# A change to a kernel

A Trainium2 kernel in raw Bass. Each change is traced through the code before it is run; then its result is given, and at the end why.

## The inputs

From the reference program:

~~~python
kernel_name = 'mk_conv_attn_hybrid_d2_conv_nchw256_r4_12e807'
~~~

The reference program's inputs, by name, type and shape:

~~~text
x: float32 [4, 64, 16, 16]
L0_conv_w1: float32 [16, 64]
L0_conv_gamma: float32 [16]
L0_conv_beta: float32 [16]
L0_conv_mean: float32 [16]
L0_conv_var: float32 [16]
L0_conv_w2: float32 [196, 16]
L0_conv_b2: float32 [196]
L0_conv_wp: float32 [64, 64]
L1_attn_Wq: float32 [64, 512]
L1_attn_Wk: float32 [64, 512]
L1_attn_Wv: float32 [64, 512]
L1_attn_Wo: float32 [512, 64]
L1_ffn_Wr: float32 [64, 8]
L1_ffn_br: float32 [8]
L1_ffn_W1: float32 [8, 64, 128]
L1_ffn_b1: float32 [8, 128]
L1_ffn_W2: float32 [8, 128, 64]
L1_ffn_b2: float32 [8, 64]
L1_ffn_gamma: float32 [64]
L1_ffn_beta: float32 [64]
~~~

## The kernel

This version passes the check below. Parts that the changes do not touch are left out, as marked.

~~~python
from contextlib import ExitStack
import concourse.bass as bass
from concourse import mybir
F32 = mybir.dt.float32
BF16 = mybir.dt.bfloat16
U32 = mybir.dt.uint32
ALU = mybir.AluOpType
ACT = mybir.ActivationFunctionType
AX = mybir.AxisListType
P = 128
B, C, H, W = 4, 64, 16, 16
HW = H * W
BH = B // 2
TOK = P
NS = HW // TOK
NT = BH * NS * 2
NQ = BH * NS
K = 7
PAD = K // 2
GC = 16
G = C // GC
CR = C // 4
QUAD = 32
GPAIR = QUAD // GC
HP = H // 2
WINR = K + 1
TAP0 = 2 * W - 1
TAPS = TAP0 + P + 1
EDGES = [*range(PAD), *range(W - PAD, W)]
YBLK = 4
WB = W // YBLK
YROWS = [(1, 1), (1, 2), (1, 3), None, (2, 1), (2, 2), (3, 1)]
PART1, PART2, PART3 = slice(0, 4 * CR), slice(4 * CR, 6 * CR), slice(6 * CR, 7 * CR)
BIAS0 = 7 * CR
GRP = C // 2
HEADS = 8
EXP = 8
FF = 128
TOPK = 2
CAPACITY = -(-B * HW * 5 // (4 * EXP))
EPS = 1e-5
BANK = 512
NBANK = 8
F_BN, F_MASK, F_W1, F_PICK = 0, 4, 6, 6 + 2 * CR
F_GROUP = F_PICK + 4 * CR
F_END = F_GROUP + P
C_ID, C_BLK, C_MEAN = 0, P, 2 * P
C_ROW = C_MEAN + 1
C_HALF = C_ROW + C
C_SIGN = C_HALF + B
C_OFFS = C_SIGN + B * TOPK
C_OWN = C_OFFS + B * TOPK
C_END = C_OWN + 2 * GPAIR
HH = HEADS // 2
VC = C + 1
ROW0 = 2 * HEADS * BH
B2COL = 300
WARM = {"start": 7, "stats": 2, "bands": 1, "norm1": 1, "gram": 1,
        "values": 1, "m": 2, "output": 2, "norm2": 1,
        "logits": 2, "choice": 2}
CHUNKS = [
    ("gn0", "V"), ("gn1", "V"), ("y", "A"), ("x0", "A"), ("ys0", "V"), ("ys1", "V"), ("ys2", "A"), ("ys3", "A"), ("x1", "A"),
    ("w0", "V"), ("w1", "V"), ("w2", "A"), ("w3", "A"), ("w4", "V"), ("w5", "A"), ("w6", "V"), ("w7", "A"), ("x2", "A"), ("x3", "A"),
    ("t0", "O"), ("t1", "O"), ("t2", "O"), ("t3", "O"), ("d0", "A"), ("d1", "V"), ("d2", "A"), ("d3", "V"),
    ("gram", "V"), ("gq00", "V"), ("gq01", "V"), ("gq10", "A"), ("gq11", "A"), ("a00", "V"), ("a01", "V"), ("a10", "V"), ("a11", "V"),
    ("avar", "A"), ("rows", "A"), ("eT", "A"), ("o0", "O"), ("v00", "V"), ("v01", "V"), ("v10", "V"), ("v11", "V"),
    ("o1", "O"), ("o2", "O"), ("o3", "O"), ("m", "V"),
    ("fsum", "V"), ("fT", "A"), ("logits", "V"), ("loads", "V"), ("u0", "O"), ("u1", "O"), ("u2", "O"), ("u3", "O"),
    ("h00", "A"), ("h01", "A"), ("h10", "A"), ("h11", "A"), ("gates", "V"), ("h20", "A"), ("h21", "A"), ("h30", "A"), ("h31", "A"),
    ("y0", "V"), ("y1", "V"),
]
INDEX = {name: j for j, (name, _) in enumerate(CHUNKS)}
SHARED = {"m": "v00", "gates": "h00", "h20": "h00", "h21": "h01", "h30": "h10", "h31": "h11", "y0": "h00", "y1": "h01"}
UNCOUNTED = ("t0", "t1", "t2", "t3", "o0", "o1", "o2", "o3", "rows", "eT", "u0", "u1", "u2", "u3")
WRITTEN = {name: sum(1 for other, _ in CHUNKS[:j + 1] if other not in UNCOUNTED) for j, (name, _) in enumerate(CHUNKS)}
def homes():
    home, earlier, last, ring = {}, {}, {}, 0
    for name, _ in CHUNKS:
        if name in SHARED:
            home[name] = home[SHARED[name]]
        else:
            home[name] = ring
            ring = (ring + 1) % NBANK
        earlier[name] = last.get(home[name])
        last[home[name]] = name
    return home, earlier
HOME, EARLIER = homes()
FIRST = [(t, k, l) for t in range(BH) for k in range(TOPK) for l in range(2)]
def reads_until(j):
    return sum(1 for _, r in CHUNKS[:j + 1] if r == CHUNKS[j][1])
def build(nc, d, out):
    with ExitStack() as ctx:
        def sb(name, shape, dt=F32):
            return ctx.enter_context(nc.sbuf_tensor(name, shape, dt))
        def sem(name):
            return ctx.enter_context(nc.semaphore(name))
# ... lines 97 to 99 left out
        front = sb("front", [P, F_END])
# ... lines 101 to 122 left out
        cen = sb("cen", [P, P])
        wpm = sb("wpm", [P, 1])
        wpc = sb("wpc", [P, GPAIR, 2, C])
        wq = sb("wq", [P, HEADS * C])
        wk = sb("wk", [P, HEADS, C])
        wvT = sb("wvT", [P, HEADS, VC])
        wo = sb("wo", [P, HH, C])
        wr = sb("wr", [P, EXP])
        br = sb("br", [1, EXP])
        fw1 = sb("fw1", [P, EXP, FF])
        fw2 = sb("fw2", [P, EXP, C])
# ... lines 134 to 139 left out
        xg = sb("xg", [P, 2 * HW])
# ... lines 141 to 181 left out
        fT = sb("fT", [P, BH, HW])
# ... lines 183 to 192 left out
        w1s = sb("w1s", [P, BH, TOPK, FF])
        w2s = sb("w2s", [P, B, TOPK, C])
        b1s = sb("b1s", [P, B, TOPK])
# ... lines 196 to 208 left out
        ps = ctx.enter_context(nc.psum_tensor("ps", [P, NBANK, BANK], F32))
        def bank(name):
            return ps[:, HOME[name], :]
        written = sem("psum_written")
        read_v = sem("psum_read_by_vector")
        read_a = sem("psum_read_by_scalar")
        read_o = sem("psum_sums_read_by_scalar")
        v_seq = sem("vector_steps")
        dma = {k: sem("loaded_" + k) for k in ("const", "x", "xg", "front", "w2", "wp", "wq", "wk", "wv", "wo", "wr", "w_ffn", "fb1", "fb2", "gamma", "beta", "br", "cen")}
        stored = sem("stored")
        const = {k: sem("made_" + k) for k in ("rsq", "taps", "m", "xp", "ones", "eps", "zeros", "bias_rows")}
        made = {k: sem("done_" + k) for k in (
            "taps", "e", "wqs", "wks", "wqm", "wkm", "wqc", "wkc", "prob", "f", "gate", "w1s", "w1s_g", "w2s", "w2s_g", "b1s", "b1s_g", "w2_means", "w2_centred", "b2_centred", "bias_columns", "bias_columns_g", "bias_scaled", "bias_sums", "spread_of", "residual", "ffn_columns", "n_squares", "ffn", "w2c_g", "bn_std", "e_g", "e_nb", "attn_in", "f_g",
            "e_rs", "f_rs", "f_nb", "attn_out", "e_var", "e_std", "f_var", "f_std", "n_std", "n_rs", "result",
            "tap_parts", "score_deviations_inverted", "row_sums_inverted", "values_weighted", "group_variances", "group_deviations", "projection_means", "projection_centred", "squares_summed", "input_stats", "input_variances", "input_roots", "e_inverse",
# ... lines 224 to 228 left out
        block = ctx.enter_context(nc.Block())
        def wait_chunk(eng, name):
            eng.wait_ge(written, WRITTEN[name])
        def wait_read(eng, name):
            j = INDEX[name]
            eng.wait_ge({"V": read_v, "A": read_a, "O": read_o}[CHUNKS[j][1]], reads_until(j))
        def involution_reads(eng, copy, names, read):
            for name in names:
                wait_chunk(eng, name)
                src = bank(name)
                i = int(name[1:])
                if name[0] == "x":
                    t_, q = divmod(4 * i, HP)
                    copy(xw[:, t_, q:q + 4, :], src).then_inc(read, 1)
                else:
                    g, w0 = i % G, 8 * (i // G)
                    copy(wt[:, :, :, :, :, g, w0:w0 + 8].rearrange("p l t q r w -> p (l t q) r w"),
                         src.rearrange("p (w r q) -> p q r w", w=8, r=2)).then_inc(read, 1)
        def spread_read(eng, copy, half, read):
            wait_chunk(eng, f"ys{2 * half + 1}")
            two = HOME[f"ys{2 * half}"]
            copy(yc[0:BIAS0, 8 * half:8 * half + 8, :, :, :].rearrange("p (j w) r l q -> p j (w r l q)", j=2),
                 ps[0:BIAS0, two:two + 2, 0:HW]).then_inc(read, 2)
        def read_product(eng, copy, i, read):
            wait_chunk(eng, f"d{i}")
            copy(dsb[:, i, :, :].rearrange("p g (h w) -> p g h w", h=8),
                 bank(f"d{i}")[:, 0:2 * P].rearrange("p (h g w) -> p g h w", h=8, g=GPAIR)).then_inc(read, 1)
        def choice(eng, b):
            return nc.values_load_multi_w_load_instructions(
                pick[b:b + 1, :], engines=[eng.engine], min_val=0, max_val=EXP - 1,
                skip_runtime_bounds_check_because="pick keeps the low three bits only, so it is below EXP")[1]
        def first_layer(eng, b, copied, bias):
            t_, l = divmod(b, 2)
            r = slice(l * C, (l + 1) * C)
            mine = choice(eng, b)
            for k in range(TOPK):
                eng.tensor_copy(w1s[r, t_, k, :].unsqueeze(1), fw1[r, bass.ds(mine[k], 1), :]).then_inc(copied, 1)
            if l:
                eng.wait_ge(copied, TOPK * (t_ + 1))
            for k in range(TOPK):
                eng.tensor_copy(b1s[:, b, k:k + 1], fb1T[:, bass.ds(mine[k], 1)]).then_inc(bias, 1)
            return mine
        def second_layer(eng, b, mine, scaled):
            for k in range(TOPK):
                eng.tensor_scalar(w2s[:, b, k, :].unsqueeze(1), fw2[:, bass.ds(mine[k], 1), :], gate[:, b, k:k + 1], None, ALU.mult).then_inc(scaled, 1)
        def edge_taps(copy, v, done):
            w = EDGES[v - 1]
            lo, hi = max(0, PAD - w), min(K, W + PAD - w)
            at = TAP0 - PAD
            dst = taps[:, :, v, at:at + K * W].rearrange("p g (i j) -> p g i j", j=W)[:, :, :, lo:hi]
            copy(dst, w2c[:, :, :, lo:hi]).then_inc(done, 1)
        def high_half(ap):
            return ap.bitcast(BF16).rearrange("p (n two) -> p n two", two=2)[:, :, 1]
        @block.sync
        def _(sp):
            sp.dma_start(front[:, :], d["front"]).then_inc(dma["front"], 16)
            sp.dma_start(w2r[:, :], d["w2r"]).then_inc(dma["w2"], 16)
            sp.dma_start(x[:, :, :], d["x"].rearrange("(t u) c h w -> (u c) t (h w)", t=BH)).then_inc(dma["x"], 16)
            sp.dma_start(wpg[:, :, :, :], d["wpg"]).then_inc(dma["wp"], 16)
            sp.dma_start(cen[:, :], d["cen"]).then_inc(dma["cen"], 16)
            for l in range(2):
                sp.dma_start(wq[l * C:(l + 1) * C, :], d["L1_attn_Wq"]).then_inc(dma["wq"], 16)
            for l in range(2):
                sp.dma_start(wk[l * C:(l + 1) * C, :, :], d["L1_attn_Wk"].rearrange("c (h e) -> c h e", h=HEADS)).then_inc(dma["wk"], 16)
            sp.wait_ge(made["attn_in"], 1)
            sp.dma_start(wvT[:, :, :], d["wvT"]).then_inc(dma["wv"], 16)
            sp.dma_start(fb1T[:, :], d["b1T"]).then_inc(dma["fb1"], 16)
            sp.dma_start(wo[:, :, :], d["wo"]).then_inc(dma["wo"], 16)
            for l in range(2):
                sp.dma_start(gcol[l * C:(l + 1) * C, :], d["L1_ffn_gamma"].rearrange("(c o) -> c o", o=1)).then_inc(dma["gamma"], 16)
            sp.dma_start(betas[:, :, :], d["betas"]).then_inc(dma["beta"], 16)
            sp.dma_start(b2T[:, :], d["b2T"]).then_inc(dma["fb2"], 16)
            for l in range(2):
                sp.dma_start(fw1[l * C:(l + 1) * C, :, :], d["L1_ffn_W1"].rearrange("e c f -> c e f")).then_inc(dma["w_ffn"], 16)
            sp.dma_start(fw2[:, :, :], d["L1_ffn_W2"].rearrange("e f j -> f e j")).then_inc(dma["w_ffn"], 16)
            for i in range(NQ):
                sp.wait_ge(made["result"], i + 1)
                sp.dma_start(out[i // NS, i % NS], res[:, 2 * i:2 * i + 2, :]).then_inc(stored, 16)
            sp.wait_ge(stored, 16 * NQ)
        @block.gpsimd
        def _(pool):
            def zero(ap, name):
                return pool.memset(ap, 0.0).then_inc(const[name], 1)
            zero(xp[:, :, 0:PAD, :], "xp")
            zero(xp[:, :, PAD + H:, :], "xp")
            zero(taps[:, 0:G // 2, :, :], "taps")
            for l in range(2):
                pool.dma_start(wr[l * C:(l + 1) * C, :], d["L1_ffn_Wr"]).then_inc(dma["wr"], 16)
            pool.dma_start(br[:, :], d["L1_ffn_br"].rearrange("(o e) -> o e", o=1)).then_inc(dma["br"], 16)
            pool.wait_ge(made["tap_parts"], 1)
            pool.wait_ge(const["taps"], 2)
            for v in (1, 2, 5):
                edge_taps(pool.tensor_copy, v, made["taps"])
# ... lines 322 to 325 left out
            pool.wait_ge(made["wkm"], 1)
            pool.tensor_tensor(wk[:, :, :], wk[:, :, :], wkm[:, :].unsqueeze(2).to_broadcast([P, HEADS, C]), ALU.subtract).then_inc(made["wkc"], 1)
            pool.wait_ge(made["wqs"], 1)
            pool.tensor_scalar(wqm[:, :], wqs[:, :], 1.0 / C, None, ALU.mult).then_inc(made["wqm"], 1)
# ... lines 330 to 340 left out
            pool.wait_ge(made["input_roots"], 1)
            pool.tensor_tensor(e[:, :, :], ts[:, :, :], norms["e"][2][:, :].unsqueeze(2).to_broadcast([P, NT, C]), ALU.mult).then_inc(made["e"], 1)
            pool.wait_ge(dma["const"], 16)
            pool.tensor_copy(spread_of[:, 0, :], ident).then_inc(made["spread_of"], 1)
            pool.wait_ge(dma["gamma"], 32)
            pool.tensor_scalar(spread_of[:, 1, :], ident, gcol[:, 0:1], None, ALU.mult).then_inc(made["spread_of"], 1)
            pool.wait_ge(dma["w_ffn"], 48)
            pool.wait_ge(made["w2_means"], 1)
            pool.tensor_scalar(w2m[:, :], w2m[:, :], 1.0 / C, None, ALU.mult).then_inc(made["w2_means"], 1)
            pool.wait_ge(made["w2_means"], 2)
            pool.tensor_tensor(fw2[:, :, :], fw2[:, :, :], w2m[:, :].unsqueeze(2).to_broadcast([P, EXP, C]), ALU.subtract).then_inc(made["w2_centred"], 1)
            pool.wait_ge(dma["beta"], 16)
            wait_read(pool, "o3")
            pool.tensor_tensor(t2b[:, :, :].rearrange("p (i l) c -> p i (l c)", l=2), t2[:, :, :].rearrange("p (i l) c -> p i (l c)", l=2),
                               betas[:, :, :].rearrange("p l c -> p (l c)").unsqueeze(1).to_broadcast([P, NQ, P]), ALU.add).then_inc(made["residual"], 1)
            pool.wait_ge(dma["fb1"], 16)
            pool.wait_ge(made["w2_centred"], 1)
            pool.wait_ge(made["residual"], 1)
            pool.wait_ge(made["b2_centred"], 1)
            pool.wait_ge(made["choice"], 1)
            chosen = {}
            for i, b in enumerate((1, 3)):
                chosen[b] = first_layer(pool, b, made["w1s_g"], made["b1s_g"])
                pool.wait_ge(made["b1s_g"], TOPK * (i + 1))
            for i, b in enumerate((1, 3)):
                for k in range(TOPK):
                    pool.tensor_copy(w2c_g[:, i, k, :].unsqueeze(1), fw2[:, bass.ds(chosen[b][k], 1), :]).then_inc(made["w2c_g"], 1)
            pool.wait_ge(made["w2c_g"], 2 * TOPK)
            for i, b in enumerate((1, 3)):
                for k in range(TOPK):
                    pool.tensor_copy(b2g[C:, i, k:k + 1], b2c[C:, bass.ds(chosen[b][k], 1)]).then_inc(made["bias_columns_g"], 1)
        @block.scalar
        def _(act):
            act.dma_start(xg[:, :], d["x"].rearrange("b (g r) h w -> (b g) (r h w)", r=2)).then_inc(dma["xg"], 16)
            act.dma_start(consts[:, :], d["consts"]).then_inc(dma["const"], 16)
            act.preload_act_table(ACT.Sqrt)
            def copy(dst, src):
                return act.activation(dst, src, ACT.Copy)
            def root(k, i):
                _, mv, sd, _ = norms[k]
                act.wait_ge(made[k + "_var"], i + 1)
                act.activation(sd[:, 2 * i:2 * i + 2], mv[:, 2 * i:2 * i + 2, 1], ACT.Sqrt, bias=eps[:, :]).then_inc(made[k + "_std"], 1)
            def apply(k, dst, src, i):
                _, _, sd, nb = norms[k]
                j = 2 * i + 1
                act.wait_ge(made[k + "_nb"], i + 1)
                act.activation(dst[:, j, :], src[:, j, :], ACT.Identity, scale=sd[:, j:j + 1], bias=nb[:, i:i + 1]).then_inc(made[k + "_g"], 1)
            def center_input(i):
                act.wait_ge(made["squares_summed" if i % 2 == 0 else "input_stats"], i // 2 + 1)
                copy(t[:, 2 * i:2 * i + 2, :], bank(f"t{i}")[:, 0:P]).then_inc(read_o, 1)
            def sum_squares(i):
                act.wait_ge(made["attn_in"], i + 1)
                for j in (2 * i, 2 * i + 1):
                    ins = act.activation(tq[:, j, :], bank(f"t{i}")[:, (j - 2 * i) * C:(j - 2 * i + 1) * C], ACT.Square, accum_out=ss[:, j:j + 1])
                ins.then_inc(made["squares_summed"], 1)
            def scale_input(i, j):
                act.wait_ge(made["e_inverse"], i + 1)
                act.activation(ts[:, j, :], t[:, j, :], ACT.Copy, scale=evr[:, j:j + 1]).then_inc(made["scaled_by_scalar"], 1)
            def read_output(i):
                act.wait_ge(made["attn_out"], i + 1)
                copy(t2[:, 2 * i:2 * i + 2, :], bank(f"o{i}")[:, 0:P]).then_inc(read_o, 1)
            act.wait_ge(const["eps"], 1)
            act.wait_ge(dma["front"], 16)
            act.activation(bn_t[:, 0:1], bnv[:, 3:4], ACT.Sqrt, bias=eps[:, :]).then_inc(made["bn_std"], 1)
            act.wait_ge(made["channel_moments"], 1)
            act.activation(gd[:, 0:1], gmv[:, 1:2], ACT.Sqrt, bias=eps[:, :]).then_inc(made["group_deviations"], 1)
            act.wait_ge(dma["w2"], 16)
            copy(w2a[:, :], w2r[:, :]).then_inc(made["w2_first"], 1)
            act.wait_ge(made["w2_rest"], 1)
# ... lines 410 to 503 left out
        def _(dve):
            steps = [0]
            def mark(ins):
                steps[0] += 1
                ins.then_inc(v_seq, 1)
            def after_mark():
                dve.wait_ge(v_seq, steps[0])
            def link(ins):
                mark(ins)
                after_mark()
            def newton(cases):
                for r, _, tmp in cases:
                    ins = dve.tensor_tensor(tmp, r, r, ALU.mult)
                link(ins)
                for _, v, tmp in cases:
                    ins = dve.scalar_tensor_tensor(tmp, tmp, -0.5, v, ALU.mult, ALU.mult)
                link(ins)
                for r, _, tmp in cases:
                    ins = dve.scalar_tensor_tensor(r, tmp, 1.5, r, ALU.add, ALU.mult)
                link(ins)
            counted = {}
            def stats(k, src, i):
                for j in (2 * i, 2 * i + 1):
                    ins = dve.bn_stats(norms[k][0][:, j, :], src[:, j, :])
                mark(ins)
                counted[k, i] = steps[0]
            def moments(k, i):
                st, mv, _, _ = norms[k]
                dve.wait_ge(v_seq, counted[k, i])
                dve.bn_aggr(mv[:, 2 * i, :], st[:, 2 * i, :])
                dve.bn_aggr(mv[:, 2 * i + 1, :], st[:, 2 * i + 1, :]).then_inc(made[k + "_var"], 1)
            def invert(k, i):
                sd = norms[k][2][:, 2 * i:2 * i + 2]
                dve.wait_ge(made[k + "_std"], i + 1)
                dve.reciprocal(sd, sd).then_inc(made[k + "_rs"], 1)
            def shift(k, i):
                _, mv, sd, nb = norms[k]
                j = 2 * i + 1
                dve.wait_ge(made[k + "_var"], i + 1)
                dve.wait_ge(made[k + "_rs"], i + 1)
                dve.scalar_tensor_tensor(nb[:, i:i + 1], mv[:, j, 0:1], -1.0, sd[:, j:j + 1], ALU.mult, ALU.mult).then_inc(made[k + "_nb"], 1)
            def apply(k, dst, src, i, tiles=1):
                _, mv, sd, _ = norms[k]
                dve.wait_ge(made[k + "_var"], i + 1)
                dve.wait_ge(made[k + "_rs"], i + 1)
                for j in range(2 * i, 2 * i + tiles):
                    ins = dve.tensor_scalar(dst[:, j, :], src[:, j, :], mv[:, j, 0:1], sd[:, j:j + 1], ALU.subtract, ALU.mult)
                ins.then_inc(made[k], 1)
# ... lines 552 to 578 left out
            def normalise(i):
                wait_chunk(dve, f"gn{i}")
                dve.tensor_scalar(xp[:, i, PAD:PAD + H, :], x[:, i, :].rearrange("p (h w) -> p h w", h=H),
                                  bank(f"gn{i}")[:, 0:1], bank(f"gn{i}")[:, 1:2], ALU.subtract, ALU.mult).then_inc(read_v, 1)
# ... lines 583 to 612 left out
            def input_stats(i):
                dve.wait_ge(made["attn_in"], i + 1)
                for j in (2 * i, 2 * i + 1):
                    ins = dve.bn_stats(norms["e"][0][:, j, :], bank(f"t{i}")[:, (j - 2 * i) * C:(j - 2 * i + 1) * C])
                ins.then_inc(made["input_stats"], 1)
            def input_moments(i):
                st, mv, _, _ = norms["e"]
                dve.wait_ge(made["input_stats"], i // 2 + 1)
                dve.bn_aggr(mv[:, 2 * i, :], st[:, 2 * i, :])
                dve.bn_aggr(mv[:, 2 * i + 1, :], st[:, 2 * i + 1, :]).then_inc(made["e_var"], 1)
            def input_variance(i):
                if i % 2 == 0:
                    dve.wait_ge(made["squares_summed"], i // 2 + 1)
                    ins = dve.tensor_scalar(ev[:, 2 * i:2 * i + 2], ss[:, 2 * i:2 * i + 2], 1.0 / C, EPS, ALU.mult, ALU.add)
                else:
                    dve.wait_ge(made["e_var"], i // 2 + 1)
                    ins = dve.tensor_scalar(ev[:, 2 * i:2 * i + 2], norms["e"][1][:, 2 * i:2 * i + 2, 1], EPS, None, ALU.add)
                ins.then_inc(made["input_variances"], 1)
            def input_inverse(i):
                dve.wait_ge(made["input_variances"], i + 1)
                dve.reciprocal(evr[:, 2 * i:2 * i + 2], ev[:, 2 * i:2 * i + 2]).then_inc(made["e_inverse"], 1)
            def input_scale(i):
                j = 2 * i
                wait_read(dve, f"t{i}")
                dve.wait_ge(made["e_inverse"], i + 1)
                dve.tensor_tensor(ts[:, j:j + 2, :], t[:, j:j + 2, :], evr[:, j:j + 2].unsqueeze(2).to_broadcast([P, 2, C]), ALU.mult).then_inc(made["scaled_by_vector"], 1)
# ... lines 639 to 672 left out
                two = HOME[f"v{i}0"]
                src = ps[:, two:two + 2, 0:HH * VC].rearrange("p l (k c) -> p l k c", c=VC)
                dve.reciprocal(rsum[:, i, :, :], src[:, :, :, C]).then_inc(made["row_sums_inverted"], 1)
                dve.wait_ge(made["row_sums_inverted"], i + 1)
                dve.tensor_tensor(pv[:, i, :, :, :, :].rearrange("p l k t c -> p l (k t) c"), src[:, :, :, 0:C],
                                  rsum[:, i, :, :].unsqueeze(3).to_broadcast([P, 2, HH, C]), ALU.mult).then_inc(read_v, 2)
            dve.wait_ge(dma["w_ffn"], 48)
            dve.reduce_sum(w2m[:, :], fw2[:, :, :], AX.X).then_inc(made["w2_means"], 1)
            dve.wait_ge(const["m"], 1)
            wait_chunk(dve, "m")
            dve.tensor_copy(m[0:C, :, 0, :], bank("m")[0:C, BANK - BH * C:].rearrange("p (t j) -> p t j", t=BH)).then_inc(read_v, 1)
            dve.wait_ge(made["m_read_by_scalar"], 1)
            dve.tensor_copy(b2c[:, :], bank("m")[:, B2COL:B2COL + EXP]).then_inc(made["b2_centred"], 1)
            for step, i in (stats, 0), (stats, 1), (moments, 0), (stats, 2), (moments, 1), (stats, 3), (invert, 0), (moments, 2), (shift, 0), \
                    (invert, 1), (moments, 3), (apply, 0), (shift, 1), (invert, 2), (apply, 1), (shift, 2), (invert, 3), (apply, 2), (shift, 3), (apply, 3):
# ... lines 688 to 692 left out
                else:
                    step("f", i)
            wait_chunk(dve, "fsum")
            dve.tensor_tensor(fsm[:, :].rearrange("p (t l) -> p t l", l=2), bank("fsum")[:, 0:BH].unsqueeze(2).to_broadcast([P, BH, 2]),
                              half_of.rearrange("p (t l) -> p t l", l=2), ALU.mult).then_inc(read_v, 1)
            wait_chunk(dve, "logits")
            dve.tensor_reduce(rs[:, 0:1], bank("logits")[0:B, 0:EXP], AX.X, ALU.max, negate=True).then_inc(read_v, 1)
            dve.wait_ge(made["exp_first"], 1)
            dve.reciprocal(rs[:, 2:3], rs[:, 1:2]).then_inc(made["row_sum_inverted"], 1)
            wait_chunk(dve, "loads")
            dve.tensor_scalar(rsc[:, :], bank("loads")[0:B, 0:EXP], float(HW) / CAPACITY, 1.0, ALU.mult, ALU.max).then_inc(read_v, 1)
            wait_read(dve, "loads")
            link(dve.reciprocal(rsc[:, :], rsc[:, :]))
            dve.scalar_tensor_tensor(rt[:, 1, :], rt[:, 0, :], rs[:, 2:3], rsc[:, :], ALU.mult, ALU.mult).then_inc(made["scaled_first_softmax"], 1)
            dve.wait_ge(made["scaled_first_softmax"], 1)
            dve.max(top[:, :], rt[:, 1, :]).then_inc(made["two_best"], 1)
            dve.wait_ge(made["two_best"], 1)
            link(dve.max_index(topi[:, :], top[:, :], rt[:, 1, :]))
            dve.tensor_scalar(pick[:, :], topi[:, 0:TOPK], EXP - 1, None, ALU.bitwise_and).then_inc(made["choice"], 1)
            dve.wait_ge(made["choice"], 1)
            dve.wait_ge(dma["w_ffn"], 48)
            dve.wait_ge(dma["fb1"], 16)
            chosen = {0: first_layer(dve, 0, made["w1s"], made["b1s"])}
            dve.wait_ge(made["exp_second"], 2)
            dve.reciprocal(rs[:, 4:5], rs[:, 3:4])
            dve.tensor_scalar(rs[:, 5:6], etop[:, 0:1], etop[:, 1:2], 0.5, ALU.subtract, ALU.mult).then_inc(made["gate_difference"], 1)
            chosen[2] = first_layer(dve, 2, made["w1s"], made["b1s"])
            dve.wait_ge(made["gate_tanh"], 1)
            dve.wait_ge(dma["const"], 16)
            dve.scalar_tensor_tensor(gdiag[:, :], sign_of, rs[:, 6:7], offs_of, ALU.mult, ALU.add).then_inc(made["gate_rows"], 1)
            wait_chunk(dve, "gates")
            dve.tensor_copy(gate[:, :, :].rearrange("p b k -> p (b k)"), bank("gates")[:, 0:B * TOPK]).then_inc(read_v, 1)
            wait_read(dve, "gates")
            dve.wait_ge(made["w2_centred"], 1)
            def second_layer_copied(i, b):
                dve.wait_ge(made["w2c_g"], TOPK * (i + 1))
                dve.tensor_tensor(w2s[:, b, :, :], w2c_g[:, i, :, :], gate[:, b, :].unsqueeze(2).to_broadcast([P, TOPK, C]), ALU.mult).then_inc(made["w2s_g"], 1)
# ... lines 730 to 732 left out
            for i, b in enumerate((0, 2)):
                for k in range(TOPK):
                    dve.tensor_copy(b2g[0:C, i, k:k + 1], b2c[0:C, bass.ds(chosen[b][k], 1)]).then_inc(made["bias_columns"], 1)
            second_layer(dve, 2, chosen[2], made["w2s"])
            second_layer_copied(1, 3)
# ... lines 738 to 759 left out
        def _(pe):
            def begin(name):
                if EARLIER[name]:
                    wait_read(pe, EARLIER[name])
                return bank(name)
            def mm(dst, lhsT, rhs, start=True, stop=True):
                return pe.matmul(dst, lhsT, rhs, start=start, stop=stop)
            def keep_warm(name, n):
                dst = begin(name)
                for _ in range(n):
                    mm(dst, zeros[:, 0:P], zeros[:, :])
# ... lines 771 to 789 left out
            def windows(i):
                dst = begin(f"x{i}")
                for j in range(4):
                    t_, q = divmod(4 * i + j, HP)
                    ins = pe.transpose(dst[:, j * P:(j + 1) * P], xp[:, t_, 2 * q:2 * q + WINR, :], ident)
                ins.then_inc(written, 1)
            def spread(src, rows, done=False):
                for j in range(YBLK):
                    blk_ = slice(2 * CR * j, 2 * CR * (j + 1))
                    for l in range(2):
                        ins = mm(bank(f"ys{j}")[rows, 0:HW].rearrange("p (v o l q) -> p v o l q", v=WB, o=2, l=2)[:, :, :, l, :],
                                 ypick[blk_, l, 0:rows.stop - rows.start], high_half(src[blk_, :]).rearrange("p (v o q) -> p v o q", v=WB, o=2))
                    if done:
                        ins.then_inc(written, 1)
# ... lines 804 to 830 left out
            def centred_x(i):
                t_, s = divmod(i, NS)
                mm(begin(f"t{i}")[:, 0:P], x[:, t_, s * TOK:(s + 1) * TOK], cen[:, :], True, False)
# ... lines 834 to 839 left out
            def group_product(i):
                t_, s = divmod(i, NS)
                dst = begin(f"d{i}")
                wait_read(pe, f"x{i}")
                for j in range(4):
                    q = 4 * s + j
                    for quad in range(P // QUAD):
                        l, g = divmod(quad * GPAIR, G)
                        r = slice(quad * QUAD, (quad + 1) * QUAD)
                        ins = mm(dst[r, j * C:(j + 1) * C], xw[:, t_, q, r], wt[:, l, t_, q, :, g:g + GPAIR, :])
                ins.then_inc(written, 1)
            def project(i):
                wait_read(pe, f"d{i}")
                for g in range(GPAIR):
                    ins = mm(bank(f"t{i}")[:, 0:P], dsb[:, i, g, :], wpc[:, g, :, :], False, g == GPAIR - 1)
                ins.then_inc(made["attn_in"], 1)
            def residual(i):
                t_, s = divmod(i, NS)
                dst = begin(f"o{i}")[:, 0:P]
                mm(dst, x[:, t_, s * TOK:(s + 1) * TOK], ident, True, False)
                for g in range(GPAIR):
                    mm(dst, dsb[:, i, g, :], wpg[:, g, :, :], False, False)
# ... lines 862 to 870 left out
            def gram_part(i, dst):
                t_, s = divmod(i, NS)
                wait_read(pe, f"t{i}")
                if i % 2:
                    pe.wait_ge(made["scaled_by_vector"], i // 2 + 1)
                else:
                    pe.wait_ge(made["scaled_by_scalar"], i // 2 + 1)
                    pe.wait_ge(made["scaled_by_pool"], i // 2 + 1)
                return mm(dst[:, t_ * P:(t_ + 1) * P], t[:, 2 * i:2 * i + 2, :], ts[:, 2 * i:2 * i + 2, :], s == 0, s == NS - 1)
# ... lines 880 to 955 left out
            for i in range(HH):
                if i % 2 == 0:
                    if i == 0:
                        residual(3)
                        dst = begin("m")[:, BANK - BH * C:]
                        pe.wait_ge(dma["fb2"], 16)
                        mm(bank("m")[:, B2COL:B2COL + EXP], cen[:, :], b2T[:, :])
                    else:
# ... lines 964 to 981 left out
            for i in range(NQ):
                t_, s = divmod(i, NS)
                pe.wait_ge(made["f"], i + 1)
                pe.wait_ge(made["f_g"], i + 1)
                ins = mm(fsum_[:, t_:t_ + 1], f[:, 2 * i:2 * i + 2, :], meanw, s == 0, s == NS - 1)
                if i == NQ - 1:
# ... lines 988 to 993 left out
            dst = begin("logits")[0:B, 0:EXP]
            pe.wait_ge(const["ones"], 1)
            pe.wait_ge(dma["br"], 16)
            mm(dst, ones[0:1, 0:B], br[:, :], True, False)
            pe.wait_ge(dma["wr"], 32)
            wait_read(pe, "fsum")
            mm(dst, fsm[:, :], wr[:, :], False, True).then_inc(written, 1)
            dst = begin("loads")[0:B, 0:EXP]
            keep_warm("h00", WARM["logits"])
            pe.wait_ge(made["row_sum_inverted"], 1)
            wait_read(pe, "logits")
            mm(dst, rs[:, 2:3].to_broadcast([B, B]), rt[:, 0, :]).then_inc(written, 1)
            wait_read(pe, "fT")
            pe.wait_ge(made["spread_of"], 2)
            for i in range(NQ):
                t_, s = divmod(i, NS)
                mm(begin(f"u{i}")[:, 0:2 * P], fT[:, t_, s * TOK:(s + 1) * TOK], spread_of[:, :, :], True, False)
            pe.wait_ge(made["choice"], 1)
            keep_warm("h00", WARM["choice"])
            for i, (t_, k, l) in enumerate(FIRST):
                r = slice(l * C, (l + 1) * C)
                if i == 2 * TOPK:
                    dst = begin("gates")[:, 0:B * TOPK]
                    pe.wait_ge(made["gate_rows"], 1)
                    mm(dst, ones[0:B, :], gdiag[:, :]).then_inc(written, 1)
                pe.wait_ge(made["w1s_g" if l else "w1s"], TOPK * t_ + k + 1)
                mm(begin(f"h{TOPK * t_ + k}{l}")[:, 0:HW], w1s[r, t_, k, :], fT[r, t_, :]).then_inc(written, 1)
            for t_ in range(BH):
                pe.wait_ge(made["w2s"], TOPK * (t_ + 1))
                pe.wait_ge(made["w2s_g"], t_ + 1)
                dst = begin(f"y{t_}")
                for k in range(TOPK):
                    for l in range(2):
                        b = 2 * t_ + l
                        wait_read(pe, f"h{TOPK * t_ + k}{l}")
                        ins = mm(dst[l * C:(l + 1) * C, 0:HW], w2s[:, b, k, :], h[:, b, k, :], k == 0, k == TOPK - 1)
                ins.then_inc(written, 1)
            for i in range(NQ):
                t_, s = divmod(i, NS)
                pe.wait_ge(made["ffn_columns"], i + 1)
                mm(bank(f"u{i}")[:, 0:2 * P], ysb[:, t_, s * TOK:(s + 1) * TOK], spread_of[:, :, :], False, True).then_inc(made["ffn"], 1)
NAMES = ["x", "L1_attn_Wq", "L1_attn_Wk", "L1_ffn_Wr", "L1_ffn_br", "L1_ffn_W1",
         "L1_ffn_W2", "L1_ffn_gamma"]
def shape_constants(np):
    c = np.zeros((P, C_END), np.float32)
    p = np.arange(P)
    c[:, C_ID:C_ID + P] = np.eye(P)
    c[:, C_BLK:C_BLK + P] = (p[:, None] // C == p[None, :] // C) / (C * C)
    c[:, C_MEAN] = 1.0 / HW
    for g in range(GPAIR):
        for l in range(2):
            c[:, C_OWN + 2 * g + l] = (p // C == l) & (p % QUAD // GC == g)
    c[:, C_HALF:C_HALF + B] = p[:, None] // C == np.arange(B)[None, :] % 2
    for b in range(B):
        c[b, C_SIGN + TOPK * b:C_SIGN + TOPK * (b + 1)] = [0.5, -0.5]
        c[b, C_OFFS + TOPK * b:C_OFFS + TOPK * (b + 1)] = 0.5
    c[:, C_ROW:C_ROW + C] = 1.0 / C
    return c
def front_layout(np, w1, gamma, beta, mean, var, w2, b2, wp):
    f = np.zeros((P, F_END), np.float32)
    for i, v in enumerate((gamma, beta, mean, var)):
        f[:, F_BN + i] = np.tile(v, 2 * YBLK)
# ... lines 1056 to 1079 left out
def kernel(**inputs):
# ... lines 1081 to 1084 left out
    packed = {k: np.asarray(v) for k, v in inputs.items()}
    arrays = {"in_" + k: np.ascontiguousarray(packed[k]) for k in NAMES}
    arrays["in_front"], arrays["in_w2r"], arrays["in_wpg"] = front_layout(np, *(packed["L0_conv_" + k] for k in ("w1", "gamma", "beta", "mean", "var", "w2", "b2", "wp")))
    wvT = np.ones((2, C, HEADS, VC), np.float32)
    wvT[:, :, :, 0:C] = packed["L1_attn_Wv"].T.reshape(HEADS, C, C).transpose(1, 0, 2)
    arrays["in_wvT"] = wvT.reshape(P, HEADS, VC)
    arrays["in_wo"] = np.ascontiguousarray(packed["L1_attn_Wo"].reshape(C, HH, 2, C).transpose(2, 0, 1, 3).reshape(P, HH, C))
    arrays["in_b1T"] = np.ascontiguousarray(packed["L1_ffn_b1"].T)
    arrays["in_betas"] = np.ascontiguousarray(np.broadcast_to(packed["L1_ffn_beta"], (P, 2, C)))
    arrays["in_b2T"] = np.ascontiguousarray(np.broadcast_to(packed["L1_ffn_b2"].T, (2, C, EXP)).reshape(P, EXP))
    arrays["in_consts"] = shape_constants(np)
    c = np.arange(P) // C
    arrays["in_cen"] = np.eye(P, dtype=np.float32) - (c[:, None] == c[None, :]).astype(np.float32) / C
    dram = {k[3:]: nc.dram_tensor(k, v.shape, F32, kind="ExternalInput").ap() for k, v in arrays.items()}
    out = nc.dram_tensor("out", (BH, NS, P, 2, C), F32, kind="ExternalOutput").ap()
    build(nc, dram, out)
    r = run_bass_kernel_spmd(nc, [arrays], core_ids=[0])
    return np.asarray(r.results[0]["out"]).transpose(0, 3, 4, 1, 2).reshape(B, C, H, W)
~~~

## The check

Each version is built for the chip and then run in the instruction-level simulator with its race detector on. The run must end, and the outputs must be finite and agree with the reference within bounds. A version can fail by a data race, a semaphore race, a deadlock, NaN or inf, wrong values, a read of memory that it has not written, or a refusal by the build. The simulator fills memory that was never written with NaN and refuses most reads of bytes that still belong to an earlier tile. The race detector takes semaphore waits and drains, with what follows from them, as order. Queue order serves between TensorE's matmuls and transposes, except in the row-tile case below; on another engine it does not order a compute instruction's write after an earlier compute instruction's read, whatever the distance. It also counts as data races, when nothing orders them, two engines on one PSUM bank and 32-partition quadrant, reads included; two matmuls from different row tiles of one tiling mode into one bank and quadrant; and two Pool instructions in which different Q7 cores both read or both write the same 16 partitions, the cores being counted from each operand's start partition. A wait on an engine's compute instruction covers its earlier compute instructions. Most reads of SBUF or PSUM bytes last written under another tensor's name are refused, padding included.

## Change 1, to the kernel above

~~~diff
--- before.py
+++ after.py
@@ -65,12 +65,12 @@
     ("gram", "V"), ("gq00", "V"), ("gq01", "V"), ("gq10", "A"), ("gq11", "A"), ("a00", "V"), ("a01", "V"), ("a10", "V"), ("a11", "V"),
     ("avar", "A"), ("rows", "A"), ("eT", "A"), ("o0", "O"), ("v00", "V"), ("v01", "V"), ("v10", "V"), ("v11", "V"),
     ("o1", "O"), ("o2", "O"), ("o3", "O"), ("m", "V"),
-    ("fsum", "V"), ("fT", "A"), ("logits", "V"), ("loads", "V"), ("u0", "O"), ("u1", "O"), ("u2", "O"), ("u3", "O"),
-    ("h00", "A"), ("h01", "A"), ("h10", "A"), ("h11", "A"), ("gates", "V"), ("h20", "A"), ("h21", "A"), ("h30", "A"), ("h31", "A"),
+    ("fsum", "V"), ("fT", "A"), ("logits", "V"), ("loads", "V"), ("u0", "O"), ("u1", "O"), ("u2", "O"),
+    ("h00", "A"), ("h01", "A"), ("h10", "A"), ("h11", "A"), ("gates", "V"), ("u3", "O"), ("h20", "A"), ("h21", "A"), ("h30", "A"), ("h31", "A"),
     ("y0", "V"), ("y1", "V"),
 ]
 INDEX = {name: j for j, (name, _) in enumerate(CHUNKS)}
-SHARED = {"m": "v00", "gates": "h00", "h20": "h00", "h21": "h01", "h30": "h10", "h31": "h11", "y0": "h00", "y1": "h01"}
+SHARED = {"m": "v00", "u3": "gates", "h20": "h00", "h21": "h01", "h30": "h10", "h31": "h11", "y0": "h00", "y1": "h01"}
 UNCOUNTED = ("t0", "t1", "t2", "t3", "o0", "o1", "o2", "o3", "rows", "eT", "u0", "u1", "u2", "u3")
 WRITTEN = {name: sum(1 for other, _ in CHUNKS[:j + 1] if other not in UNCOUNTED) for j, (name, _) in enumerate(CHUNKS)}
 def homes():
@@ -214,7 +214,7 @@
         read_a = sem("psum_read_by_scalar")
         read_o = sem("psum_sums_read_by_scalar")
         v_seq = sem("vector_steps")
-        dma = {k: sem("loaded_" + k) for k in ("const", "x", "xg", "front", "w2", "wp", "wq", "wk", "wv", "wo", "wr", "w_ffn", "fb1", "fb2", "gamma", "beta", "br", "cen")}
+        dma = {k: sem("loaded_" + k) for k in ("const", "x", "xg", "front", "w2", "wp", "wq", "wk", "wv", "wo", "wr", "w_ffn", "w_second", "fb1", "fb2", "gamma", "beta", "br", "cen")}
         stored = sem("stored")
         const = {k: sem("made_" + k) for k in ("rsq", "taps", "m", "xp", "ones", "eps", "zeros", "bias_rows")}
         made = {k: sem("done_" + k) for k in (
@@ -257,17 +257,14 @@
             return nc.values_load_multi_w_load_instructions(
                 pick[b:b + 1, :], engines=[eng.engine], min_val=0, max_val=EXP - 1,
                 skip_runtime_bounds_check_because="pick keeps the low three bits only, so it is below EXP")[1]
-        def first_layer(eng, b, copied, bias):
+        def first_weights(eng, b, mine, copied):
             t_, l = divmod(b, 2)
             r = slice(l * C, (l + 1) * C)
-            mine = choice(eng, b)
             for k in range(TOPK):
                 eng.tensor_copy(w1s[r, t_, k, :].unsqueeze(1), fw1[r, bass.ds(mine[k], 1), :]).then_inc(copied, 1)
-            if l:
-                eng.wait_ge(copied, TOPK * (t_ + 1))
+        def first_bias(eng, b, mine, bias):
             for k in range(TOPK):
                 eng.tensor_copy(b1s[:, b, k:k + 1], fb1T[:, bass.ds(mine[k], 1)]).then_inc(bias, 1)
-            return mine
         def second_layer(eng, b, mine, scaled):
             for k in range(TOPK):
                 eng.tensor_scalar(w2s[:, b, k, :].unsqueeze(1), fw2[:, bass.ds(mine[k], 1), :], gate[:, b, k:k + 1], None, ALU.mult).then_inc(scaled, 1)
@@ -290,7 +287,6 @@
                 sp.dma_start(wq[l * C:(l + 1) * C, :], d["L1_attn_Wq"]).then_inc(dma["wq"], 16)
             for l in range(2):
                 sp.dma_start(wk[l * C:(l + 1) * C, :, :], d["L1_attn_Wk"].rearrange("c (h e) -> c h e", h=HEADS)).then_inc(dma["wk"], 16)
-            sp.wait_ge(made["attn_in"], 1)
             sp.dma_start(wvT[:, :, :], d["wvT"]).then_inc(dma["wv"], 16)
             sp.dma_start(fb1T[:, :], d["b1T"]).then_inc(dma["fb1"], 16)
             sp.dma_start(wo[:, :, :], d["wo"]).then_inc(dma["wo"], 16)
@@ -298,9 +294,9 @@
                 sp.dma_start(gcol[l * C:(l + 1) * C, :], d["L1_ffn_gamma"].rearrange("(c o) -> c o", o=1)).then_inc(dma["gamma"], 16)
             sp.dma_start(betas[:, :, :], d["betas"]).then_inc(dma["beta"], 16)
             sp.dma_start(b2T[:, :], d["b2T"]).then_inc(dma["fb2"], 16)
-            for l in range(2):
-                sp.dma_start(fw1[l * C:(l + 1) * C, :, :], d["L1_ffn_W1"].rearrange("e c f -> c e f")).then_inc(dma["w_ffn"], 16)
-            sp.dma_start(fw2[:, :, :], d["L1_ffn_W2"].rearrange("e f j -> f e j")).then_inc(dma["w_ffn"], 16)
+            sp.dma_start(fw2[:, :, :], d["fw2"]).then_inc(dma["w_second"], 16)
+            sp.wait_ge(made["attn_in"], 1)
+            sp.dma_start(fw1[:, :, :], d["fw1"]).then_inc(dma["w_ffn"], 16)
             for i in range(NQ):
                 sp.wait_ge(made["result"], i + 1)
                 sp.dma_start(out[i // NS, i % NS], res[:, 2 * i:2 * i + 2, :]).then_inc(stored, 16)
@@ -344,13 +340,15 @@
             pool.tensor_copy(spread_of[:, 0, :], ident).then_inc(made["spread_of"], 1)
             pool.wait_ge(dma["gamma"], 32)
             pool.tensor_scalar(spread_of[:, 1, :], ident, gcol[:, 0:1], None, ALU.mult).then_inc(made["spread_of"], 1)
-            pool.wait_ge(dma["w_ffn"], 48)
+            pool.wait_ge(dma["w_second"], 16)
             pool.wait_ge(made["w2_means"], 1)
             pool.tensor_scalar(w2m[:, :], w2m[:, :], 1.0 / C, None, ALU.mult).then_inc(made["w2_means"], 1)
             pool.wait_ge(made["w2_means"], 2)
             pool.tensor_tensor(fw2[:, :, :], fw2[:, :, :], w2m[:, :].unsqueeze(2).to_broadcast([P, EXP, C]), ALU.subtract).then_inc(made["w2_centred"], 1)
             pool.wait_ge(dma["beta"], 16)
             wait_read(pool, "o3")
+            pool.wait_ge(made["f"], NQ)
+            pool.wait_ge(made["f_g"], NQ)
             pool.tensor_tensor(t2b[:, :, :].rearrange("p (i l) c -> p i (l c)", l=2), t2[:, :, :].rearrange("p (i l) c -> p i (l c)", l=2),
                                betas[:, :, :].rearrange("p l c -> p (l c)").unsqueeze(1).to_broadcast([P, NQ, P]), ALU.add).then_inc(made["residual"], 1)
             pool.wait_ge(dma["fb1"], 16)
@@ -358,10 +356,16 @@
             pool.wait_ge(made["residual"], 1)
             pool.wait_ge(made["b2_centred"], 1)
             pool.wait_ge(made["choice"], 1)
-            chosen = {}
-            for i, b in enumerate((1, 3)):
-                chosen[b] = first_layer(pool, b, made["w1s_g"], made["b1s_g"])
-                pool.wait_ge(made["b1s_g"], TOPK * (i + 1))
+            pool.wait_ge(dma["w_ffn"], 16)
+            chosen = {1: choice(pool, 1)}
+            first_weights(pool, 1, chosen[1], made["w1s_g"])
+            chosen[3] = choice(pool, 3)
+            pool.wait_ge(made["w1s_g"], TOPK)
+            first_bias(pool, 1, chosen[1], made["b1s_g"])
+            pool.wait_ge(made["b1s_g"], TOPK)
+            first_weights(pool, 3, chosen[3], made["w1s_g"])
+            pool.wait_ge(made["w1s_g"], 2 * TOPK)
+            first_bias(pool, 3, chosen[3], made["b1s_g"])
             for i, b in enumerate((1, 3)):
                 for k in range(TOPK):
                     pool.tensor_copy(w2c_g[:, i, k, :].unsqueeze(1), fw2[:, bass.ds(chosen[b][k], 1), :]).then_inc(made["w2c_g"], 1)
@@ -676,7 +680,7 @@
                 dve.wait_ge(made["row_sums_inverted"], i + 1)
                 dve.tensor_tensor(pv[:, i, :, :, :, :].rearrange("p l k t c -> p l (k t) c"), src[:, :, :, 0:C],
                                   rsum[:, i, :, :].unsqueeze(3).to_broadcast([P, 2, HH, C]), ALU.mult).then_inc(read_v, 2)
-            dve.wait_ge(dma["w_ffn"], 48)
+            dve.wait_ge(dma["w_second"], 16)
             dve.reduce_sum(w2m[:, :], fw2[:, :, :], AX.X).then_inc(made["w2_means"], 1)
             dve.wait_ge(const["m"], 1)
             wait_chunk(dve, "m")
@@ -709,17 +713,21 @@
             dve.wait_ge(made["two_best"], 1)
             link(dve.max_index(topi[:, :], top[:, :], rt[:, 1, :]))
             dve.tensor_scalar(pick[:, :], topi[:, 0:TOPK], EXP - 1, None, ALU.bitwise_and).then_inc(made["choice"], 1)
-            dve.wait_ge(made["choice"], 1)
-            dve.wait_ge(dma["w_ffn"], 48)
-            dve.wait_ge(dma["fb1"], 16)
-            chosen = {0: first_layer(dve, 0, made["w1s"], made["b1s"])}
             dve.wait_ge(made["exp_second"], 2)
             dve.reciprocal(rs[:, 4:5], rs[:, 3:4])
             dve.tensor_scalar(rs[:, 5:6], etop[:, 0:1], etop[:, 1:2], 0.5, ALU.subtract, ALU.mult).then_inc(made["gate_difference"], 1)
-            chosen[2] = first_layer(dve, 2, made["w1s"], made["b1s"])
+            dve.wait_ge(made["choice"], 1)
+            dve.wait_ge(dma["w_ffn"], 16)
+            dve.wait_ge(dma["fb1"], 16)
+            chosen = {0: choice(dve, 0)}
+            first_weights(dve, 0, chosen[0], made["w1s"])
+            chosen[2] = choice(dve, 2)
+            first_bias(dve, 0, chosen[0], made["b1s"])
+            first_weights(dve, 2, chosen[2], made["w1s"])
             dve.wait_ge(made["gate_tanh"], 1)
             dve.wait_ge(dma["const"], 16)
             dve.scalar_tensor_tensor(gdiag[:, :], sign_of, rs[:, 6:7], offs_of, ALU.mult, ALU.add).then_inc(made["gate_rows"], 1)
+            first_bias(dve, 2, chosen[2], made["b1s"])
             wait_chunk(dve, "gates")
             dve.tensor_copy(gate[:, :, :].rearrange("p b k -> p (b k)"), bank("gates")[:, 0:B * TOPK]).then_inc(read_v, 1)
             wait_read(dve, "gates")
@@ -1005,9 +1013,11 @@
             mm(dst, rs[:, 2:3].to_broadcast([B, B]), rt[:, 0, :]).then_inc(written, 1)
             wait_read(pe, "fT")
             pe.wait_ge(made["spread_of"], 2)
-            for i in range(NQ):
+            def tokens_into_sums(i):
                 t_, s = divmod(i, NS)
                 mm(begin(f"u{i}")[:, 0:2 * P], fT[:, t_, s * TOK:(s + 1) * TOK], spread_of[:, :, :], True, False)
+            for i in range(NQ - 1):
+                tokens_into_sums(i)
             pe.wait_ge(made["choice"], 1)
             keep_warm("h00", WARM["choice"])
             for i, (t_, k, l) in enumerate(FIRST):
@@ -1018,6 +1028,7 @@
                     mm(dst, ones[0:B, :], gdiag[:, :]).then_inc(written, 1)
                 pe.wait_ge(made["w1s_g" if l else "w1s"], TOPK * t_ + k + 1)
                 mm(begin(f"h{TOPK * t_ + k}{l}")[:, 0:HW], w1s[r, t_, k, :], fT[r, t_, :]).then_inc(written, 1)
+            tokens_into_sums(NQ - 1)
             for t_ in range(BH):
                 pe.wait_ge(made["w2s"], TOPK * (t_ + 1))
                 pe.wait_ge(made["w2s_g"], t_ + 1)
@@ -1032,8 +1043,7 @@
                 t_, s = divmod(i, NS)
                 pe.wait_ge(made["ffn_columns"], i + 1)
                 mm(bank(f"u{i}")[:, 0:2 * P], ysb[:, t_, s * TOK:(s + 1) * TOK], spread_of[:, :, :], False, True).then_inc(made["ffn"], 1)
-NAMES = ["x", "L1_attn_Wq", "L1_attn_Wk", "L1_ffn_Wr", "L1_ffn_br", "L1_ffn_W1",
-         "L1_ffn_W2", "L1_ffn_gamma"]
+NAMES = ["x", "L1_attn_Wq", "L1_attn_Wk", "L1_ffn_Wr", "L1_ffn_br", "L1_ffn_gamma"]
 def shape_constants(np):
     c = np.zeros((P, C_END), np.float32)
     p = np.arange(P)
@@ -1092,6 +1102,8 @@
     arrays["in_b1T"] = np.ascontiguousarray(packed["L1_ffn_b1"].T)
     arrays["in_betas"] = np.ascontiguousarray(np.broadcast_to(packed["L1_ffn_beta"], (P, 2, C)))
     arrays["in_b2T"] = np.ascontiguousarray(np.broadcast_to(packed["L1_ffn_b2"].T, (2, C, EXP)).reshape(P, EXP))
+    arrays["in_fw1"] = np.ascontiguousarray(np.broadcast_to(packed["L1_ffn_W1"].transpose(1, 0, 2), (2, C, EXP, FF)).reshape(P, EXP, FF))
+    arrays["in_fw2"] = np.ascontiguousarray(packed["L1_ffn_W2"].transpose(1, 0, 2))
     arrays["in_consts"] = shape_constants(np)
     c = np.arange(P) // C
     arrays["in_cen"] = np.eye(P, dtype=np.float32) - (c[:, None] == c[None, :]).astype(np.float32) / C
~~~

### Trace

1. The hunks, in order.
   - `CHUNKS`/`SHARED`: `u3` moves behind `gates` and takes its bank; `gates` leaves `h00` for a ring slot.
   - New semaphore `w_second`; `w_ffn` keeps only `fw1`.
   - `first_layer` splits into `first_weights` and `first_bias`; `choice` moves to the callers.
   - SP: the `attn_in` wait moves down to just before `fw1`; `fw1` and `fw2` each become one DMA.
   - Pool: waits on `w_second`, on `f` and `f_g` at `NQ`, on `w_ffn` 16, and the gather sequence for images 1 and 3.
   - Vector: wait on `w_second`, reordered gathers, `first_bias(2)` behind `gate_rows`.
   - PE: `tokens_into_sums`, with `u3` run after the FIRST loop.
   - Host: `NAMES`, `in_fw1`, `in_fw2`.

2. Banks by hand. Up to `o3` nothing moves: v00 0, v01 1, v10 2, v11 3, o1 4, o2 5, o3 6, m shares 0. Then fsum 7, fT 0, logits 1, loads 2, u0 3, u1 4, u2 5. New: h00 6, h01 7, h10 0, h11 1, gates 2, u3 2, h20 6, h21 7, h30 0, h31 1, y0 6, y1 7. `EARLIER`: h00→o3, h01→fsum, h10→fT, h11→logits, gates→loads, u3→gates, h20→h00, h21→h01, y0→h20, y1→h21. Pairs such as h00/h01, h10/h11 and y0/y1 are adjacent.

3. Counts. `u3` is in `UNCOUNTED`, so `WRITTEN` is the same for every name. Reader V keeps loads, gates, y0, y1 in order; reader A keeps h00 to h31; reader O still has u3 as the last of twelve. The `WRITTEN["gates"]` order needs h00, h01, h10, h11 issued before gates: FIRST gives (0,0,0), (0,0,1), (0,1,0), (0,1,1), then `i == 2 * TOPK` issues gates. It agrees.

4. `keep_warm("h00", ...)` now writes bank 6, which held `o3`. Does it overwrite live sums? `begin("h00")` waits `read_o` for o3, the scalar copy into `t2`. A Vector read of that bank in the left-out f steps would not be counted there, but the first such call comes after PE waited `made["f"]` and `made["f_g"]` at 4 for fsum, and those follow every statistic. The warm matmuls set no `written`, and h00 starts its own group afterwards. The bank is free.

5. Uncounted scalar reads of logits: `exp_first` comes from lines not shown and presumably reads bank 1. Bank 1 is next written by h11, which waits `w1s_g`, which follows `choice`, which follows `exp_first` through the row sum. h10 in bank 0 waits for fT's read. Gates in bank 2 waits for the loads read. All ordered.

6. Bank 2 carries gates and then u3. The u3 first half has start=True and would wipe gates if early; `begin("u3")` waits `read_v` at gates, which is incremented by the Vector copy into `gate`. Nothing else uses bank 2 until `ysb` is accumulated with start=False, so the written bits set by the first half stand. The PSUM page of the Trainium skill says a matmul without the first flag adds where the bit is set, and a start clears only its own bank; later starts are in 6, 7, 0, 1. u0 to u2 in 3 to 5 are likewise left alone.

7. Deadlock on that wait? PE: h00..h11, gates, h20..h31, u3, y. h20 waits the scalar read of h00, which needs `b1s` at 1; Vector issues `first_bias(0)` before the `gate_tanh` wait, and Pool makes its biases without PE. h20 needs `w1s` 3, given by `first_weights(2)` before `gate_tanh`. Later `first_bias(2)` precedes `wait_chunk("gates")`, and gates need only `gate_rows`, issued just before. Vector then copies gates, releasing u3. No cycle appears in the printed lines. Scalar's order is left out; its input `gate_difference` now comes no later than before.

8. Pool's new waits on `f` and `f_g` at 4: each Vector `apply` and each scalar `apply` increments once, four times. Could f depend on `residual`? Vector's f loop follows `b2_centred`, whose inputs are PE's m bank and Scalar; Pool's `w2_means` and `w2_centred` stand before the new waits, and `spread_of` too. The f chain works from `t2`, with lines 688 to 692 unseen. `t2b` is a separate buffer, needed for the result. No loop is visible.

9. Pool cores. `first_weights` for images 1 and 3 starts at partition 64, so its core 0 touches 64-79, while `first_bias` starts at 0 and its core 4 touches those. Sequence: weights 1, wait `w1s_g` 2, bias 1, wait `b1s_g` 2, weights 3, wait `w1s_g` 4, bias 3. Each change of start partition has a completion wait, as the GPSIMD page of the Trainium skill asks. The dropped last wait, `b1s_g` at 4, stood before the `w2c_g` copies; those start at partition 0 like bias 3 and share no buffer with it. The next change, to `b2g[C:]`, waits `w2c_g` at 4, which covers bias 3. `choice(pool, 3)` only loads registers from `pick`, already behind the `choice` wait.

10. Vector: `first_bias` and `first_weights` write separate columns and need no mutual order. `pick` is read after `made["choice"]`. `rs[:, 4:5]` and `rs[:, 5:6]` keep their shared increment; `exp_second` needs `two_best`, already made.

11. DMA. `w_ffn` reaches 16 from one DMA, `w_second` 16 from another; printed waits match: Pool and Vector wait `w_second` 16 before `fw2`, and `w_ffn` 16 before `fw1`. No printed 48 remains. Moving the `attn_in` wait lets first writes to `wvT`, `wo`, `gcol` and others run earlier; their visible readers wait on their own semaphores. `attn_in` does not need `fw1`.

12. Host shapes. W1 (8,64,128) transposed (1,0,2) is (64,8,128), broadcast to (2,64,8,128), reshaped to (128,8,128): `fw1[l*C + c, e, f]`, as the two old DMAs placed it. W2 (8,128,64) becomes (128,8,64). `k[3:]` yields `fw1` and `fw2`, and no printed line uses the dropped names.

13. Weighing: remaining doubt lies in unseen lines, such as a warm-up naming `u3` or Scalar's order. The riskiest new access is u3 in the gates bank, closed by `wait_read(pe, EARLIER[name])` on the gates copy. The forecast is a pass.

Verdict before the run: it passes the check (chance of passing: 85 in 100).

### Result

The version passed the check. It also gave the right result on a Trainium2 chip.

## Why change 1 passed

A near version failed with a data race:

~~~text
RaceCondition: Single-core race (core 0)
READ(fw1) without proper synchronization with prior op WRITE(fw1) that updates loaded_w_ffn to 32, but this READ only waited on loaded_w_ffn >= 0. The prior op is SDMA packets on HWDGE queue of SP (qSPDynamicHW) engines 0,1,2,3,4,5,6,7,8,9,10,11,12,13,14,15 (#18 on engine 0).
Prior Instruction I-71 :  SP DMACopy out=[dt.float32@fw1_set+65536:[[1024, 64], [1, 1024]]] in=[dt.float32@in_fw1_set:[[1024, 64], [1, 1024]]] queue=qSPDynamicHW mode=Copy oob_is_err=True cce_op=AluOpType.bypass single_packet=False ant_dge_precooked=False  update:S[loaded_w_ffn]+=16
[cut]
~~~

From that version to this one:

~~~diff
--- before.py
+++ after.py
@@ -297,6 +297,5 @@
             sp.dma_start(fw2[:, :, :], d["fw2"]).then_inc(dma["w_second"], 16)
             sp.wait_ge(made["attn_in"], 1)
-            for l in range(2):
-                sp.dma_start(fw1[l * C:(l + 1) * C, :, :], d["fw1"]).then_inc(dma["w_ffn"], 16)
+            sp.dma_start(fw1[:, :, :], d["fw1"]).then_inc(dma["w_ffn"], 16)
             for i in range(NQ):
                 sp.wait_ge(made["result"], i + 1)
@@ -358,4 +357,5 @@
             pool.wait_ge(made["b2_centred"], 1)
             pool.wait_ge(made["choice"], 1)
+            pool.wait_ge(dma["w_ffn"], 16)
             chosen = {1: choice(pool, 1)}
             first_weights(pool, 1, chosen[1], made["w1s_g"])
@@ -718,5 +718,5 @@
             dve.tensor_scalar(rs[:, 5:6], etop[:, 0:1], etop[:, 1:2], 0.5, ALU.subtract, ALU.mult).then_inc(made["gate_difference"], 1)
             dve.wait_ge(made["choice"], 1)
-            dve.wait_ge(dma["w_ffn"], 32)
+            dve.wait_ge(dma["w_ffn"], 16)
             dve.wait_ge(dma["fb1"], 16)
             chosen = {0: choice(dve, 0)}
@@ -1103,5 +1103,5 @@
     arrays["in_betas"] = np.ascontiguousarray(np.broadcast_to(packed["L1_ffn_beta"], (P, 2, C)))
     arrays["in_b2T"] = np.ascontiguousarray(np.broadcast_to(packed["L1_ffn_b2"].T, (2, C, EXP)).reshape(P, EXP))
-    arrays["in_fw1"] = np.ascontiguousarray(packed["L1_ffn_W1"].transpose(1, 0, 2))
+    arrays["in_fw1"] = np.ascontiguousarray(np.broadcast_to(packed["L1_ffn_W1"].transpose(1, 0, 2), (2, C, EXP, FF)).reshape(P, EXP, FF))
     arrays["in_fw2"] = np.ascontiguousarray(packed["L1_ffn_W2"].transpose(1, 0, 2))
     arrays["in_consts"] = shape_constants(np)
~~~

The easiest place to break was Pool's cover for `fw1`. Before the change Pool's `pool.wait_ge(dma["w_ffn"], 48)`, placed before `w2m`, covered all three weight loads. The change makes it `pool.wait_ge(dma["w_second"], 16)`, which covers only `fw2`. Pool still reads `fw1` in `first_weights(pool, 1, ...)` and `first_weights(pool, 3, ...)`. `made["choice"]`, `made["residual"]` and the others concern other data.

The line that closes it is `pool.wait_ge(dma["w_ffn"], 16)`, before `chosen = {1: choice(pool, 1)}`. The near version lacks it. There the message names a read that "only waited on loaded_w_ffn >= 0" against the DMA that brings the semaphore to 32. That DMA's output begins at `fw1_set+65536`; with 1024 elements a row that is partition 64, the half that images 1 and 3 read. Vector waited for 32 there and reads only partitions 0 to 63 of `fw1`, so by the printed lines the reader is Pool; the part of the message shown does not name it.

In the passing version one DMA fills all 128 partitions, so 16 is the full count. The deciding rule is in the check: waits order the accesses. The DMA page agrees that only the full increment means the data landed.

The `u3` move holds too: `begin("u3")` waits for Vector's read of `gates` in bank 2.

The trace in hindsight. The forecast was right. Step 11 decided it: `w_ffn` 16 before `fw1` on Pool and Vector, though without quoting the Pool line; step 13 ranked the `u3` bank higher.

False: step 1, "`fw1` and `fw2` each become one DMA": `fw2` was one already, `fw1` went from two to one. Step 3, "`WRITTEN` is the same for every name": `WRITTEN["u3"]` itself grows by five, for h00, h01, h10, h11 and gates now stand before it; no printed line waits on it. Step 6, "later starts are in 6, 7, 0, 1": after `u3` only y0 and y1 start, banks 6 and 7. Step 9, "as the GPSIMD page": that page asks a wait for reading another core's writes; the core rule here is the check's. Step 12, "no printed line uses the dropped names": `packed["L1_ffn_W1"]` and `packed["L1_ffn_W2"]` do, harmlessly.

Steps 4, 5, 7 and 8 leaned on left-out lines; the pass settles those doubts for this version.

To carry over. When one load semaphore is split in two, list every engine that reads each buffer and check that each is still ordered behind that buffer's load, by its own wait for the full count or by what follows from other waits; an early wait may have covered a much later read.
